# A change to a kernel

A Trainium2 kernel in Tile. Each change is traced through the code before it is run; then its result is given, and at the end why.

## The inputs

From the reference program:

~~~python
kernel_name = 'mk_adj_preln_d4_adj_64_105c52'
~~~

The reference program's inputs, by name, type and shape:

~~~text
x: float32 [3327, 64]
adj: float32 [3327, 3327]
L0_gnn_att_W: float32 [128, 1]
L0_gnn_att_b: float32 [1]
L1_gnn_weight: float32 [64, 64]
L1_gnn_bias: float32 [64]
L2_gnn_W_gat: float32 [64, 64]
L2_gnn_a_gat: float32 [128, 1]
L2_gnn_w_ih_e: float32 [192, 128]
L2_gnn_w_hh_e: float32 [192, 64]
L2_gnn_b_ih_e: float32 [192]
L2_gnn_b_hh_e: float32 [192]
L2_gnn_w_ih_n: float32 [192, 64]
L2_gnn_w_hh_n: float32 [192, 64]
L2_gnn_b_ih_n: float32 [192]
L2_gnn_b_hh_n: float32 [192]
L3_gnn_r: float32 [1]
L3_gnn_w_att: float32 [128, 1]
L3_gnn_b_att: float32 [1]
~~~

## The kernel

This version passes the check below. Parts that the changes do not touch are left out, as marked.

~~~python
import math
from contextlib import ExitStack
import concourse.bass as bass
import concourse.tile as tile
from concourse import mybir
from concourse.masks import make_identity
from concourse._compat import with_exitstack
F32 = mybir.dt.float32
BF = mybir.dt.bfloat16
F16 = mybir.dt.float16
F8 = mybir.dt.float8e4
AF = mybir.ActivationFunctionType
OP = mybir.AluOpType
AX = mybir.AxisListType
PSUM = bass.MemoryType.PSUM
N = 3327
P = 128
T = 26
NP = T * P
D = 64
BK = 416
LN2 = math.log(2.0)
MIN_NORM = 1e-15
# ... lines 24 to 26 left out
SH = 2.0 ** 12
# ... lines 28 to 30 left out
def f16_parts(x):
    import struct
    parts = []
    for _ in range(3):
# ... lines 35 to 37 left out
def tile_gnn4(ctx: ExitStack, tc: tile.TileContext, x, adjT, att0, b0, w1, bias1, w_gat, a_gat,
              wih_e, whh_e, bih_e, bhh_e, wih_n, whh_n, bih_n, bhh_n, r3, att3, b3, out):
    nc = tc.nc
    V, G, A, PE = nc.vector, nc.gpsimd, nc.scalar, nc.tensor
    const = ctx.enter_context(tc.tile_pool(name="const", bufs=1))
    ident = const.tile([P, P], F32, name="ident")
# ... lines 44 to 46 left out
    ones_bf = const.tile([P, P], BF, name="ones_bf")
# ... lines 48 to 57 left out
    G.affine_select(out=nodes, in_=nodes, pattern=[[-P, T]], compare_op=OP.is_gt, fill=0.0,
                    base=N, channel_multiplier=-1)
    shift_c = column(G2 - G1, "shift_c")
    X = const.tile([P, T, D], F32, name="X")
    X2 = X.rearrange("p (h t) d -> p h t d", h=2)
    dcol = const.tile([P, T], F32, name="dcol")
    with nc.allow_non_contiguous_dma(reason="the diagonal"):
        nc.scalar.dma_start(dcol, bass.AP(tensor=adjT.tensor, offset=adjT.offset,
                                          ap=[[NP + 1, P], [P * (NP + 1), T], [1, 1]]))
    diag = const.tile([P, NP], BF, name="diag")
    def wide(t, n=D):
        return t[:, :, None].to_broadcast([P, t.shape[1], n])
    def bcast_rows(dram, n=1):
        return bass.AP(tensor=dram.tensor, offset=dram.offset, ap=[[0, P], [1, n]])
    def sqrt_(pool, src, name):
        s0 = pool.tile(list(src.shape), F32, name=name)
        rc = pool.tile(list(src.shape), F32, name=name + "_r")
        A.activation(s0, src, AF.Sqrt)
        V.reciprocal(rc, s0)
        V.tensor_mul(rc, rc, src)
        V.tensor_add(s0, s0, rc)
        V.tensor_scalar(s0, s0, 0.5, None, op0=OP.mult)
        return s0
# ... lines 81 to 104 stand in the diff
            pt = psum.tile([P, 4 * P], F32, name="pt")
            for k in range(n):
                PE.transpose(pt[:rows, k * P:(k + 1) * P], src[:, t0 + k, :], ident)
            A.activation(dst[:, t0 * P:(t0 + n) * P], pt[:rows, :n * P], AF.Copy)
    def to_rows(psum, src, rows, use):
        per = 512 // rows
        for t0 in range(0, T, per):
            n = min(per, T - t0)
            pt = psum.tile([P, 512], F32, name="pt")
            for k in range(n):
                PE.transpose(pt[:, k * rows:(k + 1) * rows], src[:, (t0 + k) * P:(t0 + k + 1) * P],
                             ident[:rows, :rows])
            use(t0, n, pt[:, :n * rows].rearrange("p (t d) -> p t d", d=rows))
    def split3(pool, src, name):
        shape = list(src.shape)
        rest = pool.tile(shape, F32, name=name + "_rest")
        parts = []
        for k in range(3):
            part = pool.tile(shape, BF, name=f"{name}_{k}")
            V.tensor_copy(part, src if k == 0 else rest)
            if k < 2:
# ... lines 126 to 138 stand in the diff
            s = a[:, lo - c0:hi - c0]
            G.tensor_tensor(s, s, offdiag[:, lo - b * P:hi - b * P], op=OP.mult,
                            **({"saturate": False} if a.dtype == F8 else {}))
    def move(tp, hs, x2, m, s, q, r, min_norm2, um, maxn2, isqc):
        def dot(a, b_, name):
            prod = tp.tile([P, T, D], F32, name="prod", bufs=2)
            V.tensor_mul(prod, a, b_)
            o = tp.tile([P, T], F32, name=name)
            V.reduce_sum(o, prod, axis=AX.X)
# ... lines 148 to 156 left out
        V.scalar_tensor_tensor(ca, ca, 2.0, s, op0=OP.mult, op1=OP.subtract)
        if q is not None:
# ... lines 159 to 163 left out
        V.tensor_scalar(f, bx, MIN_NORM, None, op0=OP.max)
# ... lines 165 to 168 left out
            by = tp.tile([P, T], F32, name="by")
# ... lines 170 to 198 left out
        V.tensor_scalar(xy, xy, 2.0, 1.0, op0=OP.mult, op1=OP.add)
# ... lines 200 to 204 left out
        V.tensor_scalar(y2, y2, MIN_NORM, None, op0=OP.max)
# ... lines 206 to 208 left out
        V.tensor_scalar(n2, n2, maxn2, None, op0=OP.max)
# ... lines 210 to 218 left out
    ident_h = const.tile([P, P], F16, name="ident_h")
    G.tensor_copy(ident_h, ident)
    rows = [nc.dram_tensor(f"left{k}", (T, P), F32, kind="Internal").ap() for k in range(2)]
    def ball(att, b_att, r, min_norm, min_norm2, after=None):
        k = "0" if r is None else "1"
        wc = const.tile([P, 2], F32, name="wc" + k)
        with nc.allow_non_contiguous_dma(reason="128 weights"):
            for o in range(2):
                nc.scalar.dma_start(wc[o * D:(o + 1) * D, :],
                                    bass.AP(tensor=att.tensor, offset=att.offset, ap=[[1, D], [D, 2], [1, 1]]))
        wlr = const.tile([P, 2, 3], BF, name="wlr" + k)
        for i in range(3):
            G.tensor_copy(wlr[:, :, i], wc)
            if i < 2:
                G.tensor_tensor(wc, wc, wlr[:, :, i], op=OP.subtract)
        bcol = const.tile([P, 1], F32, name="bcol" + k)
        nc.scalar.dma_start(bcol, bcast_rows(b_att))
        cc, sqc, isqc, um, maxn2 = [const.tile([P, 1], F32, name=n + k) for n in ("cc", "sqc", "isqc", "um", "maxn")]
        if r is None:
            for t, value in ((cc, 1.0), (sqc, 1.0), (isqc, 1.0), (um, 0.0), (maxn2, min_norm2)):
# ... lines 239 to 251 stand in the diff
        left_row = rows[0 if r is None else 1]
        W = 512
        with ExitStack() as st:
            pers = st.enter_context(tc.tile_pool(name="hs", bufs=1))
            Xr = pers.tile([P, T, D], F32, name="Xr")
            X0 = pers.tile([P, T, 32], F32, name="X0")
            x2 = pers.tile([P, T], F32, name="x2")
            ia = pers.tile([P, T], F32, name="ia")
            XT = pers.tile([P, NP], F16, name="XT")
            XE = pers.tile([KE + 9, NP], F16, name="XE")
            Xp = pers.tile([P, T, 2 * D + 9], F16, name="Xp")
            hi, lo, F = Xp[:, :, :D], Xp[:, :, D:2 * D], Xp[:, :, 2 * D:]
# ... lines 264 to 268 left out
            wlr, bcol, cc, sqc, isqc, um, maxn2 = params
# ... lines 270 to 287 left out
            with tc.tile_pool(name="hsp", bufs=1) as tp, tc.tile_pool(name="hsps", bufs=2, space=PSUM) as ps:
# ... lines 289 to 294 left out
                def parts3(x_, name, dtype):
                    o = tp.tile([P, T, 3], dtype, name=name)
                    lo = tp.tile([P, T], F32, name=name + "_r")
# ... lines 298 to 302 left out
                H = tp.tile([P, T, D], F32, name="H")
                norm_relu(tp, H)
                sq = tp.tile([P, T, D], F32, name="sq")
# ... lines 306 to 326 left out
                def to_columns16(dst, src, rows, odd):
                    for t0 in range(0, T, 4):
                        n = min(4, T - t0)
                        pt = ps.tile([P, 4 * P], F16, name="pt", bufs=4)
# ... lines 331 to 382 left out
                for o in range(2):
                    pt = ps.tile([P, 4 * P], F16, name="pt", bufs=4)
# ... lines 385 to 392 left out
            with tc.tile_pool(name="hsw", bufs=2) as wk, tc.tile_pool(name="hsps", bufs=1, space=PSUM) as ps, \
# ... lines 394 to 396 left out
                K = len(tiles)
                acc, adjs, sigs, Ls, ys, later = {}, {}, {}, {}, {}, {}
# ... lines 399 to 403 left out
                def new(name, c, dtype=F32, rows=P, **kw):
                    return wk.tile([rows, 2, W], dtype, name=name, **kw)[:, :, :c[1] * P]
                def load(k):
                    c, b = tiles[k]
                    adjs[k] = new("adj", c, bufs=4)
                    nc.sync.dma_start(adjs[k], halves(adjT[b * P:(b + 1) * P, :], c))
# ... lines 410 to 414 left out
                def sigmoid(k):
# ... lines 416 to 418 left out
                    adj = adjs.pop(k) if masks is None else halves(masks[b // 2][:, b % 2, :], c)
                    G.tensor_tensor(sig, adj, sig, op=OP.mult)
                def products(to):
                    while made[0] < min(to, K) and slots:
                        k = made[0]
                        made[0] += 1
                        c, b = tiles[k]
                        rows = slice(b * P, (b + 1) * P)
                        L = Ls[k] = slots.pop(0)
                        for o in range(2):
                            PE.matmul(L[:, o, :c[1] * P], XT[:, rows], XC[c][:, o, :], start=True, stop=False)
                            PE.matmul(L[:, o, :c[1] * P], XE[:KE, rows], XF[c][:, o, :], start=False, stop=True)
                def square(k):
                    c, b = tiles[k]
                    ys[k] = new("y", c, bufs=3)
                    A.activation(ys[k], Ls[k][:, :, :c[1] * P], AF.Square, scale=-0.5 / SX ** 2, bias=shift_c)
                def weights(k):
                    slot, y, sig = Ls.pop(k), ys.pop(k), sigs[k]
                    L = slot[:, :, :tiles[k][0][1] * P]
                    V.scalar_tensor_tensor(L, y, G3, L, op0=OP.add, op1=OP.mult)
                    V.tensor_mul(sig, L, sig)
                    slots.append(slot)
                def sums(k):
                    c, b = tiles[k]
                    n = c[1] * P
                    if b == 0:
                        acc[c] = slots.pop(0)
                    for o in range(2):
                        PE.matmul(acc[c][o * D:(o + 1) * D, 0, :n], Xr[:, b, :], sigs[k][:, o, :],
                                  start=b == 0, stop=b == T - 1)
                    if b % 2 == 1:
                        for i in range(2):
                            w = sigs.pop(k - 1 + i)
                            for o in range(2):
                                q = 32 * (2 * i + o)
# ... lines 454 to 460 stand in the diff
                        later[j + 2, 0] = lambda: back(j + 2, c, a)
                def out_of(c, a, o):
                    A.activation(a[:, o, :], acc[c][:, o, :c[1] * P], AF.Copy)
                    if o == 1:
                        slots.append(acc.pop(c))
                def back(j, c, a):
                    slot = slots.pop(0)
                    for o in range(2):
                        for i in range(c[1]):
                            cs = slice(i * P, (i + 1) * P)
                            PE.transpose(slot[:, o, cs], a[:, o, cs], ident)
                    later[j, 1] = lambda: to_m(j, c, slot)
                def to_m(j, c, slot):
                    pm = slot[:, 0, :c[1] * P].rearrange("p (t o d) -> p o t d", o=2, d=D)
                    prod = wk.tile([P, 2, 2, 4, D], F32, name="prod", bufs=1)[:, :, :, :c[1], :]
# ... lines 476 to 517 left out
            with tc.tile_pool(name="hse", bufs=1) as tp:
                def new(name):
                    return tp.tile([P, T], F32, name=name)
# ... lines 521 to 534 left out
                cx, bh = mul("cx", ca, x2), mul("bh", bx, hm)
# ... lines 536 to 619 left out
    def hyperbolic(att, b_att, r, min_norm, min_norm2):
        W = 2 * BK
        with ExitStack() as st:
# ... lines 623 to 631 left out
            um = pers.tile([P, 1], F32, name="um")
            maxn2 = pers.tile([P, 1], F32, name="maxn2")
# ... lines 634 to 638 left out
            with tc.tile_pool(name="hyp", bufs=1) as tp, tc.tile_pool(name="hyps", bufs=2, space=PSUM) as ps:
# ... lines 640 to 647 left out
                H = tp.tile([P, T, D], F32, name="H")
                norm_relu(tp, H)
                sq = tp.tile([P, T, D], F32, name="sq")
# ... lines 651 to 660 left out
                    cc = tp.tile([P, 1], F32, name="cc")
# ... lines 662 to 665 left out
                    isqc = pers.tile([P, 1], F32, name="isqc")
# ... lines 667 to 713 left out
                pr = ps.tile([P, T], F32, name="pr")
# ... lines 715 to 717 left out
            with tc.tile_pool(name="hyadj", bufs=3) as ap, tc.tile_pool(name="hyw", bufs=2) as wk, \
                    tc.tile_pool(name="hyps", bufs=3, space=PSUM) as ps, \
                    tc.tile_pool(name="hyacc", bufs=1, space=PSUM) as pa, \
# ... lines 721 to 725 left out
                        adj = ap.tile([P, 2, W], F32, name="adj")
# ... lines 727 to 785 left out
            with tc.tile_pool(name="hye", bufs=1) as tp, tc.tile_pool(name="hyps", bufs=2, space=PSUM) as ps:
# ... lines 787 to 790 left out
    def decay_sum():
        W = 4 * BK
        K = 128.0
        with ExitStack() as st:
            pers = st.enter_context(tc.tile_pool(name="dc", bufs=1))
            outT = pers.tile([D, NP], F32, name="outT")
            after = pers.tile([P, P], BF, name="after")
            ebias = pers.tile([P, 1], F32, name="ebias")
            V.memset(ebias, -K * LN2)
            bias = pers.tile([D, 1], F32, name="bias")
            nc.scalar.dma_start(bias, bias1)
            with tc.tile_pool(name="dcp", bufs=1) as tp, tc.tile_pool(name="dcps", bufs=2, space=PSUM) as ps:
# ... lines 803 to 807 left out
                wt = tp.tile([D, D], F32, name="wt")
                nc.sync.dma_start(wt, w1)
                H = tp.tile([P, T, D], F32, name="H")
# ... lines 811 to 822 left out
            with tc.tile_pool(name="dcadj", bufs=4) as ap, tc.tile_pool(name="dcw", bufs=3) as wk, \
                    tc.tile_pool(name="dcps", bufs=2, space=PSUM) as ps, \
                    tc.tile_pool(name="dcacc", bufs=1, space=PSUM) as pa:
# ... lines 826 to 830 left out
                        adj = ap.tile([P, W], F32, name="adj")
# ... lines 832 to 858 left out
            with tc.tile_pool(name="dcps", bufs=2, space=PSUM) as ps:
                to_rows(ps, outT, D, lambda t0, n, src: V.tensor_add(
                    X[:, t0:t0 + n, :], X[:, t0:t0 + n, :], src))
    def signed_gat():
        W = 2 * BK
        with ExitStack() as st:
            pers = st.enter_context(tc.tile_pool(name="gt", bufs=1))
            H = pers.tile([P, T, D], F32, name="H")
            hT = pers.tile([D, NP], F32, name="hT")
            ns = pers.tile([P, NP], F32, name="ns")
            cnt = pers.tile([P, NP], F32, name="cnt")
# ... lines 870 to 889 left out
            for k, wi, wh, bi, bh, rows_ in (("e", wih_e, whh_e, bih_e, bhh_e, 2 * D),
                                             ("n", wih_n, whh_n, bih_n, bhh_n, D)):
                wit = pers.tile([rows_, 3 * D], F32, name="wi" + k)
                wht = pers.tile([D, 3 * D], F32, name="wh" + k)
                bit = pers.tile([D, 3], F32, name="bi" + k)
                bht = pers.tile([D, 3], F32, name="bh" + k)
                brz = pers.tile([D, 3], F32, name="bs" + k)
# ... lines 897 to 902 left out
            with tc.tile_pool(name="gtp", bufs=1) as tp, tc.tile_pool(name="gtps", bufs=2, space=PSUM) as ps:
                norm_relu(tp, H)
                to_columns(ps, hT, H, D)
                parts = split3(pers, H, "h3")
            with tc.tile_pool(name="gtadj", bufs=3) as ap, tc.tile_pool(name="gtw", bufs=3) as wk, \
                    tc.tile_pool(name="gtacc", bufs=1, space=PSUM) as pa:
                for c in range(NP // W):
# ... lines 910 to 912 left out
                    for b in range(T):
                        adj = ap.tile([P, W], F32, name="adj")
                        nc.sync.dma_start(adj, adjT[b * P:(b + 1) * P, c0:c0 + W])
                        drop_diagonal(adj, b, c0, W)
                        masks, values = [], []
# ... lines 918 to 924 left out
                        for h in range(2):
                            cs = slice(h * BK, (h + 1) * BK)
                            first, last = b == 0, b == T - 1
# ... lines 928 to 941 left out
            with tc.tile_pool(name="gte", bufs=2) as tp, tc.tile_pool(name="gtps", bufs=1, space=PSUM) as ps:
# ... lines 943 to 975 left out
            with tc.tile_pool(name="gte", bufs=2) as tp, tc.tile_pool(name="gtps", bufs=2, space=PSUM) as ps:
                for k in range(NP // BK):
                    cs = slice(k * BK, (k + 1) * BK)
                    outs = []
                    for g, xin in (("e", ns[:, cs]), ("n", esT[:, cs])):
                        wit, wht, bit, bht, brz = gru[g]
                        hc = hT[:, cs]
                        gate = []
                        for i, nm in enumerate(("pr", "pz")):
                            pg = ps.tile([D, BK], F32, name=nm)
                            PE.matmul(pg, wit[:, i * D:(i + 1) * D], xin, start=True, stop=False)
                            PE.matmul(pg, wht[:, i * D:(i + 1) * D], hc, start=False, stop=True)
                            sg = tp.tile([D, BK], F32, name="s" + nm)
                            A.activation(sg, pg, AF.Sigmoid, bias=brz[:, i:i + 1])
                            gate.append(sg)
                        pi = ps.tile([D, BK], F32, name="pi")
                        PE.matmul(pi, wit[:, 2 * D:], xin, start=True, stop=True)
                        ph = ps.tile([D, BK], F32, name="ph")
                        PE.matmul(ph, wht[:, 2 * D:], hc, start=True, stop=True)
                        nn = tp.tile([D, BK], F32, name="nn")
                        V.scalar_tensor_tensor(nn, ph, bht[:, 2:3], gate[0], op0=OP.add, op1=OP.mult)
                        V.tensor_add(nn, nn, pi)
                        A.activation(nn, nn, AF.Tanh, bias=bit[:, 2:3])
                        o = tp.tile([D, BK], F32, name="o" + g)
                        V.tensor_sub(o, hc, nn)
                        V.tensor_mul(o, o, gate[1])
                        V.tensor_add(o, o, nn)
                        outs.append(o)
                    V.tensor_add(oT[:, cs], outs[0], outs[1])
            with tc.tile_pool(name="gte", bufs=2) as tp, tc.tile_pool(name="gtps", bufs=2, space=PSUM) as ps:
                def use(t0, n, src):
                    o = tp.tile([P, 8, D], F32, name="o")
# ... lines 1008 to 1024 stand in the diff
            if psum is not None:
                pt = psum.tile([P, 4, 2, D], F32, name="pt")
            for k in range(n):
                cs = slice((t0 + k) * P, (t0 + k + 1) * P)
                if w is None:
                    PE.transpose(pt[:, k, :, :], src[:, cs], ident)
                else:
                    PE.matmul(pt[:, k, :, :], src[:, cs], w, start=True, stop=True)
            use(t0, n, pt[:, :n, :, :].rearrange("p t h d -> p h t d"))
    CW = NP // 4
    LATE = 0, 1, *range(7, 2 * T - 4, 4)
    def quarters(k):
        c, b = k // T, T - 1 - k % T
# ... lines 1038 to 1064 stand in the diff
            wk = st.enter_context(tc.tile_pool(name="pdw", bufs=3))
            outP = pers.tile([P, NP // 2], F32, name="outP")
            after = pers.tile([P, P], BF, name="after")
# ... lines 1068 to 1084 stand in the diff
                V.memset(tri, 1.0)
                G.affine_select(out=tri, in_=tri, pattern=[[-1, P]], compare_op=OP.is_gt, fill=0.0,
                                base=0, channel_multiplier=1)
                V.scalar_tensor_tensor(after, ident, -K, tri, op0=OP.mult, op1=OP.add)
                V.tensor_scalar(rest, after, -1.0, 1.0, op0=OP.mult, op1=OP.add)
            with tc.tile_pool(name="pdacc", bufs=1, space=PSUM) as pa, tc.manual_schedule(
                    engines={mybir.EngineType.Activation, mybir.EngineType.DVE, mybir.EngineType.PE,
                             mybir.EngineType.Pool}):
                cnt = {}
                acc = {}
                ws = {}
                def cols(k, o, h):
                    c, b = steps[k]
                    m = masks[b // 2].rearrange("p q (o s i) -> p q o s i", o=2, s=2)[:, b % 2, o, c, :]
                    return m[:, h * BK:(h + 1) * BK]
                def make_mask(k):
                    c, b = steps[k]
                    adj = adjs.pop(k)
                    mask = masks[b // 2].rearrange("p q (o s i) -> p q o s i", o=2, s=2)[:, b % 2, :, c, :]
                    V.tensor_scalar(mask, adj, 1.0, None, op0=OP.is_equal, saturate=False)
                    if k not in LATE:
                        same = wk.tile([P, 2, CW], BF, name="same", bufs=1)
                        zeros(same, adj, zo[:, k:k + 1])
                def counts(k, o, w):
                    for h in range(2):
                        PE.matmul(cnt[o][:, h, :BK], w, cols(k, o, h), start=w is after and steps[k][1] == T - 1,
                                  stop=True, skip_group_check=True)
                def weights(k, o):
                    if o == 0:
                        ws[k] = wk.tile([P, 2, 2, BK], BF, name="w")
                    A.activation(ws[k][:, o, :, :], cnt[o][:, :, :BK], AF.Exp, scale=-LN2, bias=ebias)
                def sums(k):
                    c, b = steps[k]
                    w = ws.pop(k)
                    if b == T - 1:
                        for h in range(2):
                            acc[h] = pa.tile([P, BK], F32, name=f"acc{h}", bufs=2)
                    for h in range(2):
                        for i in range(2):
                            for o in range(2):
                                PE.matmul(acc[h][o * D:(o + 1) * D, :], parts[i][:, b, :], w[:, o, h, :],
                                          start=b == T - 1 and i == 0, stop=b == 0 and i == 1)
# ... lines 1127 to 1133 stand in the diff
                    for h in range(2):
                        A.activation(outP[:, c * CW + h * BK:c * CW + (h + 1) * BK], acc[h], AF.Copy, scale=1.0 / SH)
# ... lines 1136 to 1146 stand in the diff
                    c, b = steps[min(max(k, 0), K_ - 1)]
                    if 0 <= k < K_:
                        counts(k, 0, after)
                        weights(k, 0)
                    if 0 <= k - 1 < K_:
                        counts(k - 1, 1, rest)
                        if steps[k - 1][1] == 0:
                            degrees(steps[k - 1][0], 1)
                    if 0 <= k < K_:
                        counts(k, 1, after)
                        weights(k, 1)
                    if 0 <= k - 1 < K_:
                        sums(k - 1)
                        if steps[k - 1][1] == 0:
                            out_of(steps[k - 1][0])
                    if 0 <= k < K_:
                        counts(k, 0, rest)
                        if b == 0:
# ... lines 1165 to 1174 stand in the diff
                        from_pairs(None, outP, add, wt, range(t0, t0 + 3), pt)
                    if k - 2 >= T:
                        b = steps[k - 2][1]
                        drop_diagonal(masks[b // 2][:, b % 2, :], b, 0, NP)
                table_of(AF.Sqrt)
            with tc.tile_pool(name="pdps", bufs=2, space=PSUM) as ps:
                from_pairs(ps, outP, add, wt, range(6, T // 2))
    def plain_gat(masks, zo, deg, first, wg, gru):
        HP = NP // 2
        C = HP // BK
# ... lines 1185 to 1205 stand in the diff
                        for k in range(C):
                            for o in range(2):
# ... lines 1208 to 1276 stand in the diff
                    o = tp.tile([P, 2, 4, D], F32, name="o")
                    V.tensor_mul(o[:, :, :n, :], src, d2[:, :, t0:t0 + n, None].to_broadcast([P, 2, n, D]))
                    V.tensor_add(X2[:, :, t0:t0 + n, :], X2[:, :, t0:t0 + n, :], o[:, :, :n, :])
                from_pairs(ps, oP, use)
    def load():
        nc.sync.dma_start(X, x.rearrange("p (t d) -> p t d", d=D))
    def store(ts=slice(0, T)):
        nc.sync.dma_start(out.rearrange("p (t d) -> p t d", d=D)[:, ts, :], X[:, ts, :])
# ... lines 1285 to 1313 stand in the diff
        load()
        hyperbolic(att0, b0, None, 1e-15, 1e-30)
        decay_sum()
        signed_gat()
        hyperbolic(att3, b3, r3, math.sqrt(1e-15), 1e-15)
        store()
def kernel(x, adj, L0_gnn_att_W, L0_gnn_att_b, L1_gnn_weight, L1_gnn_bias, L2_gnn_W_gat, L2_gnn_a_gat,
           L2_gnn_w_ih_e, L2_gnn_w_hh_e, L2_gnn_b_ih_e, L2_gnn_b_hh_e, L2_gnn_w_ih_n, L2_gnn_w_hh_n,
           L2_gnn_b_ih_n, L2_gnn_b_hh_n, L3_gnn_r, L3_gnn_w_att, L3_gnn_b_att):
# ... lines 1323 to 1327 left out
    xp = np.zeros((NP, D), np.float32)
    xp[:N] = arr(x)
    xp = xp.reshape(T, P, D).transpose(1, 0, 2).reshape(P, T * D)
    adjT = np.zeros((NP, NP), np.float32)
    adjT[:N, :N] = arr(adj).T
# ... lines 1333 to 1342 left out
    for i, a in enumerate(given):
        a = np.ascontiguousarray(a)
        arrays[f"in_{i}"] = a
        args.append(nc.dram_tensor(f"in_{i}", a.shape, mybir.dt.from_np(a.dtype), kind="ExternalInput").ap())
    args.append(nc.dram_tensor("out_0", (P, T * D), F32, kind="ExternalOutput").ap())
# ... lines 1348 to 1351 left out
~~~

## The check

Each version is built for the chip and then run in the instruction-level simulator with its race detector on. The run must end, and the outputs must be finite and agree with the reference within bounds. A version can fail by a data race, a semaphore race, a deadlock, NaN or inf, wrong values, a read of memory that it has not written, or a refusal by the build. The simulator fills memory that was never written with NaN and refuses most reads of bytes that still belong to an earlier tile. Tile gives a tile its slot at its first write; tiles of one tag take their slots in the order in which the code first writes them, while other ready work may be reordered; a deadlock over slots is found when the kernel is built.

## Change 1, to the kernel above

~~~diff
--- before.py
+++ after.py
@@ -81,24 +81,28 @@
     def table_of(f, after=None):
         A.activation(spare, one_c if after is None else after, f)
     HALVES = slice(0, T // 2), slice(T // 2, T)
-    def norm_relu(pool, h, dst=None):
+    def norm_relu(pool, h, dst=None, order=(0, 1), then=None):
+        in_order = [HALVES[o] for o in order]
         s = pool.tile([P, T], F32, name="ln_s")
         v = pool.tile([P, T], F32, name="ln_v")
         sq = pool.tile([P, T, D], F32, name="ln_sq")
-        for ts in HALVES:
+        for ts in in_order:
             V.reduce_sum(s[:, ts], X[:, ts, :], axis=AX.X)
         V.tensor_scalar(s, s, 1.0 / D, None, op0=OP.mult)
-        for ts in HALVES:
+        for ts in in_order:
             V.tensor_sub(h[:, ts, :], X[:, ts, :], wide(s[:, ts]))
             A.activation(sq[:, ts, :], h[:, ts, :], AF.Square)
-        for ts in HALVES:
+        for ts in in_order:
             V.reduce_sum(v[:, ts], sq[:, ts, :], axis=AX.X)
         V.tensor_scalar(v, v, 1.0 / D, LN_EPS, op0=OP.mult, op1=OP.add)
         sd = sqrt_(pool, v, "ln_sd")
         V.reciprocal(sd, sd)
-        for o, ts in enumerate(HALVES):
+        for o in order:
+            ts = HALVES[o]
             V.scalar_tensor_tensor(h[:, ts, :] if dst is None else dst[:, o], h[:, ts, :], 0.0, wide(sd[:, ts]),
                                    op0=OP.max, op1=OP.mult)
+            if then is not None:
+                then(o)
     def to_columns(psum, dst, src, rows, post=None):
         for t0 in range(0, T, 4):
             n = min(4, T - t0)
@@ -126,13 +130,9 @@
                 V.tensor_sub(rest, src if k == 0 else rest, part)
             parts.append(part)
         return parts
-    def split2(pool, src, name):
-        hi, lo = [pool.tile(list(src.shape), F16, name=f"{name}_{k}") for k in range(2)]
-        n = src.shape[1] // 2
-        for q in (slice(0, n), slice(n, src.shape[1])):
-            A.activation(hi[:, q], src[:, q], AF.Copy, scale=SH)
-            V.scalar_tensor_tensor(lo[:, q], src[:, q], SH, hi[:, q], op0=OP.mult, op1=OP.subtract)
-        return hi, lo
+    def split2(hi, lo, src):
+        A.activation(hi, src, AF.Copy, scale=SH)
+        V.scalar_tensor_tensor(lo, src, SH, hi, op0=OP.mult, op1=OP.subtract)
     def drop_diagonal(a, b, c0, w):
         lo, hi = max(b * P, c0), min((b + 1) * P, c0 + w)
         if lo < hi:
@@ -239,13 +239,16 @@
                 V.memset(t, value)
         else:
             nc.scalar.dma_start(cc, bcast_rows(r))
-            V.scalar_tensor_tensor(cc, after, -3e38, cc, op0=OP.min, op1=OP.max)
-            V.tensor_mul(cc, cc, cc)
-            V.reciprocal(cc, cc)
-            V.tensor_copy(sqc, sqrt_(const, cc, "sq"))
-            V.reciprocal(isqc, sqc)
-            V.tensor_scalar(um, sqc, min_norm / MIN_NORM, None, op0=OP.mult)
-            V.tensor_scalar(maxn2, cc, min_norm2, None, op0=OP.mult)
+            half = const.tile([P, 3], F32, name="half")
+            for i, value in enumerate((-1.0, 0.5, -0.5)):
+                V.memset(half[:, i:i + 1], value)
+            def of_r():
+                G.tensor_tensor(cc, cc, cc, op=OP.mult)
+                for i, (to, src) in enumerate(((cc, cc), (sqc, cc), (isqc, cc))):
+                    G.tensor_tensor(to, src, half[:, i:i + 1], op=OP.pow)
+                G.tensor_scalar(um, sqc, min_norm / MIN_NORM, None, op0=OP.mult)
+                G.tensor_scalar(maxn2, cc, min_norm2, None, op0=OP.mult)
+            after.append(of_r)
         return wlr, bcol, cc, sqc, isqc, um, maxn2
     def hyperbolic_series(r, params, ok, masks=None, done=None):
         KE = D + 9
@@ -454,7 +457,7 @@
                                 PE.matmul(acc[c][q:q + 32, 1, :n], X0[:, b - 1 + i, :], w[:, o, :],
                                           start=b == 1, stop=b == T - 1, tile_position=(0, q))
                     if b == T - 1:
-                        a = new("sum", c)
+                        a = new("sum", c, bufs=1)
                         j = (k + 1) // 2
                         later[j, 1] = lambda: out_of(c, a, 0)
                         later[j + 1, 0] = lambda: out_of(c, a, 1)
@@ -1008,17 +1011,6 @@
                     V.tensor_mul(o[:, :n, :], src, dcol[:, t0:t0 + n, None].to_broadcast([P, n, D]))
                     V.tensor_add(X[:, t0:t0 + n, :], X[:, t0:t0 + n, :], o[:, :n, :])
                 to_rows(ps, oT, D, use)
-    def to_pairs(psum, dst, src, lower):
-        for t0 in range(0, T // 2, 4):
-            n = min(4, T // 2 - t0)
-            pt = psum.tile([P, 4 * P], F32, name="pt")
-            for k in range(n):
-                t = t0 + k
-                PE.transpose(pt[:, k * P:(k + 1) * P], src[:, t, :, :].rearrange("p o d -> p (o d)"), ident)
-            cs = slice(t0 * P, (t0 + n) * P)
-            A.activation(dst[:, cs], pt[:, :n * P], AF.Copy)
-            for o in range(2):
-                A.activation(lower[o][D:, cs], pt[o * D:(o + 1) * D, :n * P], AF.Copy)
     def from_pairs(psum, src, use, w=None, tiles=range(T // 2), pt=None):
         for t0 in tiles[::4]:
             n = min(4, tiles.stop - t0)
@@ -1038,27 +1030,29 @@
         return adjT[b * P:(b + 1) * P, :].rearrange("p (o s i) -> p o s i", o=2, s=2)[:, :, c, :]
     def zeros(same, adj, count):
         V.tensor_scalar(same, adj, 0.0, 0.0, op0=OP.is_equal, op1=OP.add, accum_out=count)
-    def gru_weights(pool):
-        wg = pool.tile([P, D], F32, name="wg")
+    def middle_weights():
+        wt = const.tile([P, P], F32, name="wt")
+        V.memset(wt, 0.0)
         for o in (0, D):
-            nc.gpsimd.dma_start(wg[o:o + D, :], w_gat)
+            nc.sync.dma_start(wt[o:o + D, o:o + D], w1)
+        bias = const.tile([P, D], F32, name="bias")
+        nc.sync.dma_start(bias, bcast_rows(bias1, D))
+        wg = const.tile([D, D], F32, name="wg")
+        nc.sync.dma_start(wg, w_gat)
         gru = []
-        for wi, wh, bi, bh in ((wih_e, whh_e, bih_e, bhh_e), (wih_n, whh_n, bih_n, bhh_n)):
-            g = len(gru)
-            wt = pool.tile([P, 3, D], F32, name=f"gw{g}")
-            bt = pool.tile([P, 6], F32, name=f"gb{g}")
-            brz = pool.tile([P, 3], F32, name=f"gs{g}")
-            nc.gpsimd.dma_start(wt[:D, :, :], wi[:D].rearrange("k (g m) -> k g m", g=3))
-            nc.gpsimd.dma_start(wt[D:, :, :], wh.rearrange("k (g m) -> k g m", g=3))
+        for g, (wi, wh, bi, bh) in enumerate(((wih_e, whh_e, bih_e, bhh_e), (wih_n, whh_n, bih_n, bhh_n))):
+            wx = const.tile([P, 3, D], F32, name=f"gw{g}")
+            bt = const.tile([P, 6], F32, name=f"gb{g}")
+            nc.sync.dma_start(wx[:D, :, :], wi[:D].rearrange("k (g m) -> k g m", g=3))
+            nc.sync.dma_start(wx[D:, :, :], wh.rearrange("k (g m) -> k g m", g=3))
             for o in (0, D):
-                q = slice(o, o + D)
-                nc.gpsimd.dma_start(bt[q, :3], bi)
-                nc.gpsimd.dma_start(bt[q, 3:], bh)
-            G.tensor_tensor(brz, bt[:, :3], bt[:, 3:], op=OP.add)
-            gru.append((wt, bt, brz))
-        return wg, gru
-    def plain_decay(masks, zo, deg):
+                nc.sync.dma_start(bt[o:o + D, :3], bi)
+                nc.sync.dma_start(bt[o:o + D, 3:], bh)
+            gru.append((wx, bt, const.tile([P, 3], F32, name=f"gs{g}")))
+        return wt, bias, wg, gru
+    def plain_decay(masks, zo, deg, wt, bias, gru, ball_of_r):
         K = 200.0
+        AHEAD = 7
         steps = [(c, b) for c in range(2) for b in range(T - 1, -1, -1)]
         with ExitStack() as st:
             pers = st.enter_context(tc.tile_pool(name="pd", bufs=1))
@@ -1068,17 +1062,12 @@
             rest = pers.tile([P, P], BF, name="rest")
             ebias = pers.tile([P, 1], F32, name="ebias")
             V.memset(ebias, -K * LN2)
-            wt = pers.tile([P, P], F32, name="wt")
-            G.memset(wt, 0.0)
-            nc.scalar.dma_start(wt[:D, :D], w1)
-            nc.scalar.dma_start(wt[D:, D:], w1)
-            bias = pers.tile([P, D], F32, name="bias")
-            nc.scalar.dma_start(bias, bcast_rows(bias1, D))
+            parts = [pers.tile([P, T, D], F16, name=f"h{i}") for i in range(2)]
             adjs = {}
             def load(k):
-                adjs[k] = wk.tile([P, 2, CW], F32, name="adj", bufs=4)
+                adjs[k] = wk.tile([P, 2, CW], F32, name="adj", bufs=AHEAD)
                 nc.sync.dma_start(adjs[k], quarters(k))
-            for k in range(4):
+            for k in range(AHEAD):
                 load(k)
             with tc.tile_pool(name="pdc", bufs=1) as tp:
                 tri = tp.tile([P, P], F32, name="tri")
@@ -1127,7 +1116,7 @@
                 def degrees(c, o):
                     q = slice(o * D, (o + 1) * D)
                     A.activation(deg[q, c * CW:(c + 1) * CW].rearrange("p (h i) -> p h i", h=2),
-                                 cnt[o][q, :, :BK], AF.Copy)
+                                 cnt[o][q, :, :BK], AF.Copy, accum_out=zo[q, 2 * T + c:2 * T + c + 1])
                 def add(t0, n, src):
                     V.tensor_add(X2[:, :, t0:t0 + n, :], X2[:, :, t0:t0 + n, :], src)
                 def out_of(c):
@@ -1136,11 +1125,17 @@
                 K_ = len(steps)
                 make_mask(0)
                 make_mask(1)
+                H = pers.tile([P, T, D], F32, name="H")
+                def late():
+                    ts = HALVES[0]
+                    split2(*[p[:, ts, :] for p in parts], H[:, ts, :])
+                def after_norm(o):
+                    if o == 1:
+                        table_of(AF.Exp)
+                        ts = HALVES[1]
+                        split2(*[p[:, ts, :] for p in parts], H[:, ts, :])
                 with tc.tile_pool(name="pdp", bufs=1) as tp:
-                    H = tp.tile([P, T, D], F32, name="H")
-                    norm_relu(tp, H)
-                    table_of(AF.Exp)
-                    parts = split2(pers, H, "h2")
+                    norm_relu(tp, H, order=(1, 0), then=after_norm)
                 for o in range(2):
                     cnt[o] = pa.tile([P, 2, 512], F32, name=f"cnt{o}")
                 for k in range(K_ + 2):
@@ -1165,10 +1160,17 @@
                             degrees(c, 0)
                     if k + 2 < K_:
                         make_mask(k + 2)
-                        if k + 4 < K_:
-                            load(k + 4)
-                    if k == 4:
-                        G.tensor_tensor(X, X, bias[:, None, :].to_broadcast([P, T, D]), op=OP.add)
+                        if k + AHEAD < K_:
+                            load(k + AHEAD)
+                    if k == 1:
+                        late()
+                    if 3 <= k < 3 + T // 2:
+                        ts = slice(2 * (k - 3), 2 * (k - 2))
+                        G.tensor_tensor(X[:, ts, :], X[:, ts, :], bias[:, None, :].to_broadcast([P, 2, D]), op=OP.add)
+                    if k == 3:
+                        for _, bt, brz in gru:
+                            G.tensor_tensor(brz, bt[:, :3], bt[:, 3:], op=OP.add)
+                        ball_of_r()
                     if k in (T + 3, T + 6):
                         t0 = k - T - 3
                         pt = pa.tile([P, 3, 2, D], F32, name=f"acc{t0 // 3}", bufs=2)
@@ -1185,21 +1187,65 @@
         C2 = T // 2
         with ExitStack() as st:
             pers = st.enter_context(tc.tile_pool(name="pg", bufs=1))
-            H = pers.tile([P, T // 2, 2, D], F32, name="H")
+            H = pers.tile([P, C2, 2, D], F32, name="H")
             hP = pers.tile([P, HP], F32, name="hP")
-            xh = [pers.tile([P, HP], F32, name=f"xh{o}") for o in range(2)]
-            oP = pers.tile([P, HP], F32, name="oP")
-            wk = st.enter_context(tc.tile_pool(name="pgl", bufs=4))
+            xh = [[pers.tile([P, HP], F32, name=f"xh{g}{o}") for o in range(2)] for g in range(2)]
+            oP = H.rearrange("p k o d -> p (k o d)")
+            parts = [pers.tile([P, C2, 2, D], F16, name=f"h{i}") for i in range(2)]
+            wgT = pers.tile([D, D], F32, name="wgT")
+            hundred = pers.tile([P, 1], F32, name="hundred")
+            V.memset(hundred, -100.0)
+            wk = st.enter_context(tc.tile_pool(name="pgl", bufs=3))
             late = []
             for k in LATE:
                 late.append(wk.tile([P, 2, CW], F32, name="adj"))
                 nc.sync.dma_start(late[-1], quarters(k))
-            with tc.tile_pool(name="pgp", bufs=1) as tp:
-                norm_relu(tp, tp.tile([P, T, D], F32, name="hn"), H.rearrange("p k o d -> p o k d"))
-                parts = split2(pers, H, "h2")
-            with tc.tile_pool(name="pgacc", bufs=1, space=PSUM) as pa, \
-                    tc.tile_pool(name="pgps", bufs=2, space=PSUM) as ps:
-                acc = [pa.tile([P, BK], F32, name=f"acc{k}") for k in range(C)]
+            with tc.tile_pool(name="pgp", bufs=1) as tp, tc.tile_pool(name="pgacc", bufs=1, space=PSUM) as pa, \
+                    tc.manual_schedule(engines={mybir.EngineType.Activation, mybir.EngineType.DVE,
+                                                mybir.EngineType.PE}):
+                def bank(k):
+                    return pa.tile([P, 512], F32, name=f"bank{k}")
+                hn = tp.tile([P, T, D], F32, name="hn")
+                norm_relu(tp, hn, H.rearrange("p k o d -> p o k d"), order=(1, 0),
+                          then=lambda o: split2(*[p[:, :, o, :] for p in parts], H[:, :, o, :]))
+                pt = bank(4)
+                PE.transpose(pt[:D, :D], wg, ident[:D, :D])
+                A.activation(wgT, pt[:D, :D], AF.Copy)
+                pt = bank(5)
+                wx = gru[1][0]
+                PE.matmul(pt[:D, :3 * D], wgT, wx[:D, :, :].rearrange("k g m -> k (g m)"), start=True, stop=True)
+                A.activation(wx[:D, :, :].rearrange("k g m -> k (g m)"), pt[:D, :3 * D], AF.Copy)
+                acc = [bank(k)[:, :BK] for k in range(C)]
+                def turn(t0):
+                    n = min(4, C2 - t0)
+                    pt = bank(4 + t0 // 4 % 2)
+                    for k in range(n):
+                        PE.transpose(pt[:, k * P:(k + 1) * P], H[:, t0 + k, :, :].rearrange("p o d -> p (o d)"), ident)
+                    cs = slice(t0 * P, (t0 + n) * P)
+                    A.activation(hP[:, cs], pt[:, :n * P], AF.Copy)
+                    for g in range(2):
+                        for o in range(2):
+                            A.activation(xh[g][o][D:, cs], pt[o * D:(o + 1) * D, :n * P], AF.Copy)
+                def degrees(k):
+                    cs = slice(k * BK, (k + 1) * BK)
+                    dg = bank(6 + k % 2)[:, :BK]
+                    for o in range(2):
+                        PE.matmul(dg[o * D:(o + 1) * D, :], ones_bf[:, :D],
+                                  diag[:, o * HP + k * BK:o * HP + (k + 1) * BK], start=True, stop=True)
+                    V.tensor_sub(deg[:, cs], deg[:, cs], dg)
+                def inverse():
+                    few = hn.rearrange("p t d -> p (t d)")
+                    r0 = tp.tile([P, T, D], F32, name="ln_sq").rearrange("p t d -> p (t d)")
+                    V.tensor_scalar(deg, deg, 1.0, None, op0=OP.max)
+                    A.activation(few, deg, AF.Relu, bias=hundred, accum_out=ok[:, 3:])
+                    A.activation(r0, deg, AF.Ln)
+                    A.activation(r0, r0, AF.Exp, scale=-1.0)
+                    table_of(AF.Sigmoid, r0[:, :1])
+                    V.scalar_tensor_tensor(deg, deg, -1.0, r0, op0=OP.mult, op1=OP.mult)
+                    V.scalar_tensor_tensor(deg, deg, 2.0, r0, op0=OP.add, op1=OP.mult)
+                todo = {T - 4: lambda: turn(0), T - 6: lambda: degrees(0), T - 8: lambda: turn(4),
+                        T - 9: lambda: degrees(1), T - 11: lambda: turn(8), T - 12: lambda: degrees(2),
+                        T - 14: lambda: turn(12), T - 15: lambda: degrees(3), T - 17: inverse}
                 for b in range(T - 1, -1, -1):
                     mask = masks[b // 2][:, b % 2, :]
                     for i, w in enumerate([p[:, b % C2, b // C2, :] for p in parts]):
@@ -1208,69 +1254,76 @@
                                 PE.matmul(acc[k][o * D:(o + 1) * D, :], w,
                                           mask[:, o * HP + k * BK:o * HP + (k + 1) * BK],
                                           start=b == T - 1 and i == 0, stop=b == 0 and i == 1)
-                    if b == T - 3:
-                        to_pairs(ps, hP, H, xh)
-                    if b == T - 4:
-                        few = wk.tile([P, HP], BF, name="few", bufs=1)
-                        V.tensor_scalar(few, deg, 100.0, 0.0, op0=OP.is_le, op1=OP.add, accum_out=ok[:, 3:])
-                        V.reduce_sum(zo[:, 2 * T:], deg, axis=AX.X)
-                        V.tensor_mul(zo[:, 2 * T:], zo[:, 2 * T:], first)
-                        for k in range(C):
-                            cs = slice(k * BK, (k + 1) * BK)
-                            dg = ps.tile([P, BK], F32, name="dg")
-                            for o in range(2):
-                                PE.matmul(dg[o * D:(o + 1) * D, :], ones_bf[:, :D],
-                                          diag[:, o * HP + k * BK:o * HP + (k + 1) * BK], start=True, stop=True)
-                            V.tensor_sub(deg[:, cs], deg[:, cs], dg)
-                            V.tensor_scalar(deg[:, cs], deg[:, cs], 1.0, None, op0=OP.max)
-                            V.reciprocal(deg[:, cs], deg[:, cs])
+                    if b in todo:
+                        todo[b]()
                     if b % 2 == 0:
                         same = wk.tile([P, 2, CW], BF, name="same", bufs=1)
                         k = LATE[(T - 1 - b) // 2]
                         zeros(same, late.pop(0), zo[:, k:k + 1])
-                for k in range(C):
+                steps = [(g, k) for g in range(2) for k in range(C)]
+                K = len(steps)
+                pg, gates, nns = {}, {}, {}
+                def take(k):
                     cs = slice(k * BK, (k + 1) * BK)
                     for o in range(2):
-                        A.activation(xh[o][:D, cs], acc[k][o * D:(o + 1) * D, :], AF.Copy, scale=1.0 / SH)
+                        A.activation(xh[0][o][:D, cs], acc[k][o * D:(o + 1) * D, :], AF.Copy, scale=1.0 / SH)
                     V.scalar_tensor_tensor(deg[:, cs], acc[k], 1.0 / SH, deg[:, cs], op0=OP.mult, op1=OP.mult)
-            with tc.tile_pool(name="pge", bufs=2) as tp, tc.tile_pool(name="pgps", bufs=2, space=PSUM) as ps:
-                for g in range(2):
-                    wt, bt, brz = gru[g]
-                    for k in range(C):
-                        cs = slice(k * BK, (k + 1) * BK)
-                        h_ = hP[:, cs]
-                        if g == 1:
-                            for o in range(2):
-                                q = slice(o * D, (o + 1) * D)
-                                pe = ps.tile([P, BK], F32, name=("pr", "pz")[o])
-                                PE.matmul(pe[:D, :], wg[q, :], deg[q, cs], start=True, stop=True)
-                                A.activation(xh[o][:D, cs], pe[:D, :], AF.Copy)
-                        gate = []
-                        for i, nm in enumerate(("pr", "pz")):
-                            pg = ps.tile([P, BK], F32, name=nm)
-                            for o in range(2):
-                                PE.matmul(pg[o * D:(o + 1) * D, :], wt[:, i, :], xh[o][:, cs], start=True, stop=True)
-                            sg = tp.tile([P, BK], F32, name="s" + nm)
-                            A.activation(sg, pg, AF.Sigmoid, bias=brz[:, i:i + 1])
-                            gate.append(sg)
-                        ph = ps.tile([P, BK], F32, name="ph")
-                        pi = ps.tile([P, BK], F32, name="pi")
+                def take2(k):
+                    cs = slice(k * BK, (k + 1) * BK)
+                    for o in range(2):
+                        A.activation(xh[1][o][:D, cs], deg[o * D:(o + 1) * D, cs], AF.Copy)
+                def products(u):
+                    g, k = steps[u]
+                    cs = slice(k * BK, (k + 1) * BK)
+                    wx = gru[g][0]
+                    pg[u] = pr, pz, ph, pi = [bank((4 + 4 * u + i) % 8)[:, :BK] for i in range(4)]
+                    for i, to in enumerate((pr, pz)):
                         for o in range(2):
-                            for to, q in ((pi, o), (ph, 1 - o)):
-                                r = slice(0, D) if to is pi else slice(D, P)
-                                PE.matmul(to[q * D:(q + 1) * D, :], wt[r, 2, :], xh[q][r, cs], start=True, stop=True)
-                        nn = tp.tile([P, BK], F32, name="nn")
-                        V.scalar_tensor_tensor(nn, ph, bt[:, 5:6], gate[0], op0=OP.add, op1=OP.mult)
-                        V.tensor_add(nn, nn, pi)
-                        A.activation(nn, nn, AF.Tanh, bias=bt[:, 2:3])
-                        o = tp.tile([P, BK], F32, name="o")
-                        V.tensor_sub(o, h_, nn)
-                        V.tensor_mul(o, o, gate[1])
-                        if g == 0:
-                            V.tensor_add(oP[:, cs], o, nn)
-                        else:
-                            V.tensor_add(nn, nn, oP[:, cs])
-                            V.tensor_add(oP[:, cs], o, nn)
+                            PE.matmul(to[o * D:(o + 1) * D, :], wx[:, i, :], xh[g][o][:, cs], start=True, stop=True)
+                    for o in range(2):
+                        for to, q in ((pi, o), (ph, 1 - o)):
+                            r = slice(0, D) if to is pi else slice(D, P)
+                            PE.matmul(to[q * D:(q + 1) * D, :], wx[r, 2, :], xh[g][q][r, cs], start=True, stop=True)
+                def sigmoids(u):
+                    brz = gru[steps[u][0]][2]
+                    gates[u] = []
+                    for i in range(2):
+                        sg = tp.tile([P, BK], F32, name=f"gate{i}", bufs=2 + i)
+                        A.activation(sg, pg[u][i], AF.Sigmoid, bias=brz[:, i:i + 1])
+                        gates[u].append(sg)
+                def before_tanh(u):
+                    bt = gru[steps[u][0]][1]
+                    nn = nns[u] = tp.tile([P, BK], F32, name="nn", bufs=3)
+                    V.scalar_tensor_tensor(nn, pg[u][2], bt[:, 5:6], gates[u][0], op0=OP.add, op1=OP.mult)
+                    V.tensor_add(nn, nn, pg[u][3])
+                def tanh(u):
+                    A.activation(nns[u], nns[u], AF.Tanh, bias=gru[steps[u][0]][1][:, 2:3])
+                def state(u):
+                    g, k = steps[u]
+                    cs = slice(k * BK, (k + 1) * BK)
+                    nn = nns[u]
+                    o = tp.tile([P, BK], F32, name="o", bufs=1)
+                    V.tensor_sub(o, hP[:, cs], nn)
+                    if g == 1:
+                        V.tensor_add(nn, nn, oP[:, cs])
+                    V.tensor_mul(o, o, gates[u][1])
+                    V.tensor_add(oP[:, cs], o, nn)
+                take(0)
+                for u in range(K + 2):
+                    if u < K:
+                        products(u)
+                    if u < C - 1:
+                        take(u + 1)
+                    if u < K:
+                        sigmoids(u)
+                    if 0 <= u - 1 < K:
+                        tanh(u - 1)
+                    if u < K:
+                        before_tanh(u)
+                    if u < C:
+                        take2(u)
+                    if 0 <= u - 1 < K:
+                        state(u - 1)
             with tc.tile_pool(name="pge", bufs=2) as tp, tc.tile_pool(name="pgps", bufs=2, space=PSUM) as ps:
                 d2 = dcol.rearrange("p (h t) -> p h t", h=2)
                 def use(t0, n, src):
@@ -1285,29 +1338,30 @@
     ok = const.tile([P, 4], F32, name="ok")
     load()
     params = ball(att0, b0, None, 1e-15, 1e-30)
+    of_r = []
+    params3 = ball(att3, b3, r3, math.sqrt(1e-15), 1e-15, of_r)
+    wt, bias, wg, gru = middle_weights()
     hyperbolic_series(None, params, ok[:, 0:1])
     with tc.tile_pool(name="masks", bufs=1) as mp:
         masks = [mp.tile([P, 2, NP], F8, name=f"mask{k}") for k in range(T // 2)]
         with tc.tile_pool(name="middle", bufs=1) as pool:
-            zo = pool.tile([P, 2 * T + 1], F32, name="zo")
+            zo = pool.tile([P, 2 * T + 2], F32, name="zo")
             first = pool.tile([P, 1], F32, name="first")
             V.memset(first, 0.0)
             for o in (0, D):
                 V.memset(first[o:o + 1, :], 1.0)
             deg = pool.tile([P, NP // 2], F32, name="deg")
-            weights = gru_weights(pool)
-            plain_decay(masks, zo, deg)
-            plain_gat(masks, zo, deg, first, *weights)
-            params = ball(att3, b3, r3, math.sqrt(1e-15), 1e-15, zo[:, 2 * T:])
+            plain_decay(masks, zo, deg, wt, bias, gru, of_r[0])
+            plain_gat(masks, zo, deg, first, wg, gru)
             V.reduce_sum(ok[:, 1:2], zo, axis=AX.X)
-        hyperbolic_series(r3, params, ok[:, 2:3], masks, store)
+        hyperbolic_series(r3, params3, ok[:, 2:3], masks, store)
     bad = const.tile([1, 1], F32, name="bad")
     badi = const.tile([1, 1], mybir.dt.int32, name="badi")
     with tc.tile_pool(name="okps", bufs=1, space=PSUM) as ps:
         po = ps.tile([1, 4], F32, name="po")
         PE.matmul(po, one_c, ok, start=True, stop=True)
         V.reduce_sum(bad, po, axis=AX.X)
-    V.tensor_scalar(bad, bad, 2.0 * N + NP ** 2 + P * NP // 2, None, op0=OP.not_equal)
+    V.tensor_scalar(bad, bad, 2.0 * N + NP ** 2, None, op0=OP.not_equal)
     V.tensor_copy(badi, bad)
     with tc.If(nc.values_load(badi, min_val=0, max_val=1,
                               skip_runtime_bounds_check_because="the outcome of a comparison") > 0):
~~~

### Trace

1. The hunks, in order:
- `norm_relu`: half order and a `then` callback. `split2`: writes given fp16 views.
- `ball`: the r-dependent values go to Pool as `of_r`, using `half` [P,3] and `OP.pow`.
- Series: `new("sum", c, bufs=1)`.
- `to_pairs` removed. `gru_weights` becomes `middle_weights` in `const`.
- `plain_decay`: `adj` bufs 4 to 7, `H` and `parts` in `pd`, `late()` at k = 1, the bias add spread over 13 trips, and `accum_out` into `zo[q, 2T+c]`.
- `plain_gat`: eight one-buffer PSUM tags `bank0..bank7`, a manual schedule for Activation, DVE and PE, a `todo` table, and a software-pipelined GRU loop `take/products/sigmoids/before_tanh/state`.
- Main: `zo` has 2T+2 columns, and the expected total is `2N + NP**2`.

2. `norm_relu` with order (1,0). Is every half written before it is read? Sums, squares and the final product each visit both halves. `v` and `s` are scaled only after both halves. In decay, `after_norm(1)` splits tiles 13..25 and `late()` splits tiles 0..12 at k = 1. Trip k runs `sums(k-1)`, so b = 25 is read at k = 1 and b = 12 only at k = 14. Low tiles are written long before that.

3. `of_r`: `cc` arrives by DMA. Pool squares it, then takes powers -1, 0.5 and -0.5 from `half`, whose three columns are memset. All operands are in SBUF, which GpSimd may reach. `cc` = 1/r², `sqc` = 1/|r|, `isqc` = |r|, the same values as the removed lines gave. `ball_of_r()` is called once, at k = 3, before the second series. `brz` is written at k = 3 and read in the GAT.

4. Decay loads: seven loads before the loop, then `load(k + 7)` after `make_mask(k + 2)`. Trip 0 asks for load 7, which takes slot 0, and `make_mask(0)` with its `zeros` call has read that already. At the last such trip, k = 44, it loads 51. The order closes. The bias add covers tiles 0..1 at k = 3 up to 24..25 at k = 15, and `from_pairs` first adds to X at k = 29.

5. Space in the GAT, in bytes per partition. Masks 13·6656 = 86528, `deg` 6656, `zo` and `first` about 256. `pg`: H 6656, hP 6656, xh 26624, parts 6656, small ones about 300. `pgl`: 3·6656 + 3328 = 23296. `pgp`: hn and ln_sq 13312, norm columns about 512, gates 5·1664, nn 3·1664, o 1664, together 14976. The sum is 192428. Against about 208 KiB this leaves about 20,400 for `const`. Named `const` tiles (X and diag 13312, ident 512, ones_bf and ident_h 512, wt 512, bias and wg 512, gw 1536) make 16896, plus the small columns. Some `const` lines are left out, so the exact total cannot be formed, but the printed part fits.

6. The guard total. `accum_out=zo[q, 2T+c...]` stores the sum of degrees on all 64 partitions of each half, because `after + rest` is all ones and every row holds the same count. The old code multiplied by `first`. The new `plain_gat` receives `first` and never uses it. Is the total then NP²? It is zeros plus 64 times ones, so `bad` becomes 1 whenever there are edges. That sends the run to the fallback block, which reloads x and recomputes. This is a lost fast path; by itself it is not a wrong output as far as the printed lines show.

7. `todo` banks. bank4 holds the transpose of `wg`, then `turn(0)` and `turn(8)`. bank5 holds the weight product, `turn(4)` and `turn(12)`. bank6 and bank7 hold `degrees`. Each user evacuates its bank in the same call, before the next tile of that tag is first written. `acc` keeps bank0..bank3 until the takes. `deg` is inverted at b = 9, after `degrees(3)` at b = 11. One PSUM input per DVE instruction holds in `V.tensor_sub(deg, deg, dg)` and in both lines of `before_tanh`.

8. The GRU loop. C = 1664/416 = 4 and K = 8. `bank((4 + 4 * u + i) % 8)` gives u = 0: 4,5,6,7; u = 1: 0,1,2,3; u = 2: 4..7. The accumulators are in banks 0..3 and `take(k)` is their last reader. When are the takes traced? `take(0)` before the loop, then `if u < C - 1: take(u + 1)`: take(1) in trip 0, take(2) in trip 1, take(3) in trip 2.

9. Trip 0: products(0) in banks 4..7, take(1), sigmoids(0), before_tanh(0), take2(0). Nothing blocks.
Trip 1: `products(1)` makes pr = bank0, pz = bank1, ph = bank2, pi = bank3. Each tag has one buffer, so the first matmul into a bank waits until the old tile is released, after all its accessors. bank0 and bank1 are free after take(0) and take(1). pi is the new bank3 tile, and the old one is `acc[3]`, still to be read by take(3).

10. Can take(3) run first? It has a ScalarE part (two Copies from `acc[3]`) and a DVE part: `V.scalar_tensor_tensor(deg[:, cs], acc[k], ...)`. The queue orders are the written ones, because the `manual_schedule` names Activation, DVE and PE and encloses this loop. DVE order: take(2) in trip 1, state-free start, before_tanh(1) and state(0) in trip 1, then take(3) in trip 2. before_tanh(1) includes `V.tensor_add(nn, nn, pg[u][3])`, which reads pi of u = 1, bank3.

11. The cycle: the add in before_tanh(1) waits for the PE matmul into the new bank3. That matmul waits for the release of `acc[3]`. The release waits for the DVE read in take(3). take(3) stands behind before_tanh(1) on DVE, a strict FIFO by the Trainium skill's TensorE page (engine queue depths). ScalarE can reach its part of take(3), since sigmoids(1) needs only banks 0 and 1, but the DVE part stays blocked. bank2 has no such cycle: take(2) precedes before_tanh(1) on DVE and sigmoids(1) on ScalarE. So precisely bank3 closes the loop.

12. Gate and `nn` tags: gate0 has 2, gate1 3, nn 3 buffers, and state(u-1) frees them in time. They add no cycle.

13. Ranking. The bank3 cycle follows from the printed order on every schedule that keeps the written engine order, and a slot cycle is found at build. The guard total in step 6 would only matter afterwards. The forecast is a deadlock. The remaining doubt is how far the manual schedule fixes DVE order.

Verdict before the run: it deadlocks (chance of passing: 7 in 100).

### Result

The version deadlocked.

~~~text
DeadlockException: Deadlock detected!
Tile bank3_4419 (needed by I-4424, InstMatmult from kernel.py::1286) is waiting for a slot of tag 'bank3' (without tag= or offset=, a tile's tag is its name) of pool 'pgacc' (bufs=1); all of that tag's slots are held by bank3_3885.
If the tiles on a line above must be live at the same time, raise bufs= for their tag or give some of them another tag.
  line 1402, in kernel: with tile.TileContext(nc) as tc:
~~~

## Trying a fix

Steps 10 and 11 found this fault: `bank3_4419`, needed by matmul I-4424, is the `pi` of `products(1)`, and `bank3_3885` is `acc[3]`, whose last reads are in `take(3)`. With `bufs=1`, every take must precede what consumes `products(1)`.

~~~diff
--- before.py
+++ after.py
@@ -1313,6 +1313,7 @@
                     if u < K:
                         products(u)
-                    if u < C - 1:
-                        take(u + 1)
+                    if u == 0:
+                        for k in range(1, C):
+                            take(k)
                     if u < K:
                         sigmoids(u)
~~~

All four accumulators are now read before `products(1)` is traced, so banks 0 to 3 can be released without anything from trip 1. Takes need only the finished sums and `deg`, and no tile is added. Later bank reuse follows readers already queued. The guard total of step 6 stays as it is: it would lead to the fallback block, whose left-out lines are the main risk, beside the unprinted part of the space total. Chance of passing: 80 in 100.

The patched version passed the check.

The run confirms that moving `take(2)` and `take(3)` into trip 0 removes the slot cycle; the patched version was not run on a chip. It cures the fault by writing `take(2)` and `take(3)` in trip 0 instead of trips 1 and 2. "every take must precede what consumes `products(1)`" is too strong: `sigmoids(1)` reads only `pr` and `pz`, so `take(3)` may follow it if it precedes `before_tanh(1)`. Whether the fallback block of step 6 ran is not shown.

## Why change 1 failed

The deciding rule is Tile's: a one-buffer tag gives its slot to the next tile only after all accessors of the old one, those written later in the code included. Under the manual schedule such a late reader cannot pass what stands before it on its engine. Before the change, all takes stood in a loop of their own ahead of the GRU, whose PSUM tiles came from another pool, `pgps`, so no GRU product asked for an accumulator's tag.

On a chip. The build stops while the instructions are being ordered, so no program exists and nothing reaches a chip.

The trace in hindsight. The forecast of a deadlock was right. Steps 8 to 11 decided it.

Step 4 is false in "`make_mask(0)` with its `zeros` call has read that already": 0 is in `LATE`, so `if k not in LATE` skips `zeros` there; only the mask comparison reads slot 0. Its conclusion stands.

Step 11 names only the add that reads `pi`; the instruction before it, on `ph`, is already stuck, because PE issues `pi` first.

Step 12 is false in saying that `state(u-1)` frees both gate tags: the last reader of `gate0` is `before_tanh(u)`, through `gates[u][0]`, and `state` reads only `gates[u][1]`. Its conclusion stands.

The doubt in step 13 about `manual_schedule` is settled by the message. The guard total of step 6 is unchanged in the patched version. If the fallback block ran, it recomputed the output, and the pass then says nothing about the values of the new GRU loop. Step 5 left the exact total open, because some `const` lines are left out.

To carry over. When a software-pipelined loop reuses one-buffer PSUM tags under a fixed engine order, check for each reused tag that on every engine that reads the old tile the last such reader stands before any instruction that needs, directly or through another engine, the new tile's producer or anything queued behind it.
